# A change to a kernel

A Trainium2 kernel in Tile. Each change is traced through the code before it is run; then its result is given, and at the end why.

## The inputs

The reference program's inputs, by name, type and shape:

~~~text
L0_attn_x: float32 [2, 1024, 256]
L0_attn_Wq: float32 [256, 256]
L0_attn_bq: float32 [256]
L0_attn_Wk: float32 [256, 64]
L0_attn_bk: float32 [64]
L0_attn_Wv: float32 [256, 64]
L0_attn_bv: float32 [64]
L0_attn_Wo: float32 [256, 256]
L0_attn_bo: float32 [256]
L0_ffn_w_gate: int8 [256, 1024]
L0_ffn_w_up: int8 [256, 1024]
L0_ffn_w_down: int8 [1024, 256]
L0_ffn_s_gate: float32 [1024]
L0_ffn_s_up: float32 [1024]
L0_ffn_s_down: float32 [256]
L1_attn_Wq: float32 [256, 2048]
L1_attn_Wk: float32 [256, 2048]
L1_attn_Wv: float32 [256, 2048]
L1_attn_Wa: float32 [256, 16]
L1_attn_ba: float32 [16]
L1_attn_Wb: float32 [256, 16]
L1_attn_bb: float32 [16]
L1_attn_Wg: float32 [256, 2048]
L1_attn_Wo: float32 [2048, 256]
L1_attn_conv_q_w: float32 [2048, 1, 4]
L1_attn_conv_q_b: float32 [2048]
L1_attn_conv_k_w: float32 [2048, 1, 4]
L1_attn_conv_k_b: float32 [2048]
L1_attn_conv_v_w: float32 [2048, 1, 4]
L1_attn_conv_v_b: float32 [2048]
L1_attn_ln_w: float32 [128]
L1_attn_ln_b: float32 [128]
L1_ffn_up_weight: float32 [1024, 256]
L1_ffn_down_weight: float32 [256, 1024]
L1_ffn_up_scale: float32 [1024]
L1_ffn_down_scale: float32 [256]
L1_ffn_output_scale: float32 [1]
~~~

## The kernel

This version passes the check below. Parts that the changes do not touch are left out, as marked.

~~~python
from contextlib import ExitStack
from functools import partial
from itertools import chain
import numpy as np
import concourse.bass as bass
import concourse.tile as tile
from concourse import mybir
from concourse._compat import with_exitstack
F32 = mybir.dt.float32
F32R = mybir.dt.float32r
I8 = mybir.dt.int8
I32 = mybir.dt.int32
# ... lines 13 to 15 left out
PSUM = bass.MemoryType.PSUM
P = 128
B, T, E = 2, 1024, 256
# ... lines 19 to 25 left out
H, DK, KS = 16, 128, 4
SCALE = DK ** -0.5
HP = 2
NS = H // HP
HT = 512
HC = HT // P
# ... lines 32 to 34 left out
U = HP * HC
EPS = 1e-5
NEG = -1e30
def constants():
    i, j = np.arange(P)[:, None], np.arange(P)[None, :]
    ident = (i == j).astype(np.float32)
# ... lines 41 to 43 left out
    cosT = np.tile(np.concatenate([cos, cos], 1).T, (P // D, 1))
    sinT = np.tile(np.concatenate([-sin, sin], 1).T, (P // D, 1))
    causal = np.where(j <= i, 0.0, NEG).astype(np.float32)
    idl = np.broadcast_to(np.eye(SB, dtype=np.float32), (P, SB, SB))
    ib = np.tile(np.eye(BL, dtype=np.float32), (Q, 1))
    pat = np.zeros((P, G), np.float32)
    for g in range(G):
        pat[ROW * g + 3 * D : ROW * g + 3 * D + 2, g] = 1.0
    return {
# ... lines 53 to 55 left out
        "c_ident": ident,
        "c_rope": np.stack([cosT, sinT], axis=1),
        "c_mask": np.stack([ident, causal.T], axis=1),
    }
LEAD, SETTLE = 1.7, 0.28
SPLIT = 0.75
NEXT = 3
DELAY = 7
FSTEP = 3
GBUFS = 3
AHEAD = 4
# ... lines 67 to 75 stand in the diff
    def link(self, made):
        if self.strict and self.last is not None:
            self.tc.add_manual_dep(
                made.ins, self.last.ins.name,
                mybir.DependencyInfo(mybir.DependencyClass.NoSync, mybir.DependencyReason.DATA), reason="order",
            )
        self.last = made
        self.count += 1
        return made
def delta_rule(
    tc, a, w1d, xs, ident, load_tokens, store_tokens, mm3, sub_low, rsqrt, layernorm, open_pool, gx, gates, halves,
    before, out, up_scale, down_scale, te,
):
# ... lines 89 to 91 left out
    early = open_pool(left, "dearly", "left", 2)
    conv_pool = open_pool(left, "dconv", "left")
    x2 = open_pool(cols, "dx", "left", 2)
    pools = {}
    dram = left.enter_context(tc.tile_pool(name="ddram", bufs=2, space=bass.MemoryType.DRAM))
    ps_p = open_pool(left, "ps_p", "left", 2, PSUM)
    ps_m = open_pool(left, "ps_m", "left", 2, PSUM)
# ... lines 99 to 101 left out
        for name, bufs in (("c", 2), ("t", 1), ("l", 1)):
# ... lines 103 to 109 left out
    def bank(pool, tag, name):
        return pool.tile([P, HT], F32, name=name, tag=tag)
    def q4(t):
        return t.rearrange("p (c t) -> p c t", t=P)
    cw = load(a["conv_w"], [P, 3, H, KS], "cw")
    cb = load(a["conv_b"], [P, 3, H], "cb")
# ... lines 116 to 118 left out
    nc.vector.tensor_scalar(lnb, lnb, 0.5, None, ALU.mult)
    X = cst.tile([3 * BL, 2 * U, 2 * BL], F32, name="X", tag="X")
    nc.gpsimd.memset(X, 0.0)
    lo = cst.tile([P, 2 * U, BL], F32, name="lo", tag="lo")
    dt = cst.tile([P, 2 * U, BL], F32, name="dt", tag="dt")
# ... lines 124 to 126 left out
    halos = cst.tile([P, 3, H, KS - 1], F32, name="halos", tag="halos")
    ends = cst.tile([P, 3, H, KS - 1], F32, name="ends", tag="ends")
    def decay(hi, hd, which, tag):
        t = half_tile(early if tag == "da" else pools["w"], tag, 2)
        nc.sync.dma_start(out=t, in_=halves[hi]["dec"][which, hd].partition_broadcast(P))
        return t
    def weights(m, s):
        w = []
        for part in range(2):
            pool, name = pools["w"] if m == "g" else x2, f"w{m}{part}"
            t = pool.tile([P, 2, HP * P], F32R, name=name, tag=name, bufs=2 if m == "k" else 1)
            nc.sync.dma_start(
                out=t.bitcast(F32),
                in_=w1d[m, part][:, s * HP * P : (s + 1) * HP * P].rearrange("(k p) f -> p k f", p=P),
            )
# ... lines 142 to 148 stand in the diff
    def project(m, i, h):
        hi, s = place(i)
        if h == 0 and ("w" + m) not in st[i]:
            st[i]["w" + m] = weights(m, s)
        wh, wl = st[i]["w" + m]
        xh, xl = halves[hi]["xh"], halves[hi]["xl"]
        pp = bank(ps_p, "p", "pp")
        hs = slice(h * P, (h + 1) * P)
        for k in range(2):
            mm3(pp, wh[:, k, hs], wl[:, k, hs], xh[:, k, :], xl[:, k, :], k == 0, k == 1)
        return pp
    def carry(n):
        nc.gpsimd.memset(ends[:, n], 0.0)
        for d in range(1, KS):
            part = early.tile([P, H, KS - 1], F32, name="part", tag="tmp")
            w = cw[:, n, :, KS - 1 - d : KS - d].to_broadcast([P, H, d])
            nc.gpsimd.tensor_mul(part[:, :, 0:d], halos[:, n, :, KS - 1 - d :], w)
            nc.gpsimd.tensor_add(ends[:, n, :, 0:d], ends[:, n, :, 0:d], part[:, :, 0:d])
    def conv(m, i, h, bufs, pp):
# ... lines 168 to 212 stand in the diff
                te.link(nc.tensor.matmul(pkk[:, t], lhsT=k[:, t], rhs=k[:, t], start=True, stop=True))
            nc.vector.scalar_tensor_tensor(
# ... lines 215 to 221 stand in the diff
        else:
            st[i]["d1"] = st[i - 1]["d1"]
        for q in range(Q):
            r = slice(q * BL, (q + 1) * BL)
            nc.sync.dma_start(
                out=st[i]["d1"][q, n * U : (n + 1) * U].rearrange("u j t -> j u t"), in_=lt[r, :, r]
            )
    def split_block(i):
        t = early.tile([P, 2 * SB * SB], F32, name="ll", tag="ll", bufs=1)
        b = lambda n: t[:, n * SB * SB : (n + 1) * SB * SB].rearrange("p (j t) -> p j t", t=SB)
        return b(0), b(1), t
    def blocks(i, psum):
        NB = Q * 2 * U
        ll, tt, dd = split_block(i)
        d1 = st[i]["d1"]
        for h in range(2):
            r = slice(h * SB, (h + 1) * SB)
            nc.sync.dma_start(
                out=ll[h * NB : (h + 1) * NB], in_=d1.rearrange("q u j t -> (q u) j t")[:, r, r]
            )
        nc.sync.dma_start(out=tt.rearrange("p c r -> p (c r)"), in_=a["c_idl"])
        for q in range(Q):
# ... lines 244 to 249 stand in the diff
            n, m = j + 1, SB - 1 - j
            tmp = early.tile([P, 64], F32, name="tmp", tag="tmp")
            tm = tmp[:, 0 : n * m].rearrange("p (c r) -> p c r", r=m)
            nc.vector.tensor_mul(
# ... lines 254 to 260 stand in the diff
            out=d2_.rearrange("h q u c r -> (h q u) (c r)"), in_=tt.rearrange("p c r -> p (c r)")
        )
        for q in range(Q):
            for h in range(2):
                o = q * BL + h * SB
                nc.sync.dma_start(
                    out=dt[o : o + SB, :, h * SB : (h + 1) * SB], in_=d2_[h, q].rearrange("u c r -> c u r")
                )
# ... lines 269 to 275 stand in the diff
        with tc.high_priority():
# ... lines 277 to 300 stand in the diff
        p1 = bank(*psum, "p1").rearrange("p (u t) -> p u t", t=BL)
        with tc.high_priority():
# ... lines 303 to 389 stand in the diff
        for c in chunks:
            for h in range(HP):
                n = (c - c1) * HP + h
                oc, r1 = o[:, c, h, :], rs[:, n : n + 1]
                how = (NORM if i < last else NORM_LAST)[n]
                if how == "A":
                    nc.scalar.activation(oc, oc, AF.Identity, bias=nb[:, n : n + 1], scale=r1)
# ... lines 397 to 405 stand in the diff
            y = half_tile(pools["late"], "y", 1)[:, 0 : nc_ * P]
            nc.scalar.activation(pt, pt, AF.Identity, bias=lnb, scale=lnw)
            nc.vector.scalar_tensor_tensor(y, st[i]["gt", h][:, t1], 1.0, pt, ALU.add, ALU.mult)
            yh = pools["late"].tile([P, HT], F32R, name="yh", tag="yh", bufs=2)[:, 0 : nc_ * P]
            yl = pools["late"].tile([P, HT], F32R, name="yl", tag="yl", bufs=2)[:, 0 : nc_ * P]
# ... lines 411 to 418 stand in the diff
                    t = slice((c0 + c) * P, (c0 + c + 1) * P)
                    yh, yl = ys[h]
                    mm3(pf[:, c, :], yh[:, t], yl[:, t], wo[0][:, h, :], wo[1][:, h, :], h == 0, h == HP - 1)
            xc = x[:, c1 + c0 : c1 + c0 + 2, :]
            nc.vector.tensor_add(xc, pf, xc)
# ... lines 424 to 434 stand in the diff
        M = state[s] if hi % 2 else None
        wo = []
        for part in range(2):
            t = pools["late"].tile([P, HP, E], F32R, name=f"wo{part}", tag=f"wo{part}", bufs=1)
            nc.sync.dma_start(
                out=t.bitcast(F32),
# ... lines 441 to 448 stand in the diff
            for h in range(HP):
                r = slice(h * P, (h + 1) * P)
                te.link(nc.tensor.matmul(
                    pr[:, r], lhsT=st[i]["v", h][:, t], rhs=ident, start=True, stop=(M is None), is_transpose=True
                ))
# ... lines 454 to 468 stand in the diff
                keep = dict(tag="S", bufs=NS) if c == HC - 1 else dict(tag="M")
                Mn = pools["late"].tile([P, HP * P], F32, name="M", **keep)
                for h in range(HP):
                    r = slice(h * P, (h + 1) * P)
# ... lines 473 to 484 stand in the diff
                if M is not None:
                    te.link(nc.tensor.matmul(po[:, r], lhsT=st[i]["q", h][:, t], rhs=M[:, r], start=True, stop=False))
                te.link(nc.tensor.matmul(
                    po[:, r], lhsT=st[i]["at", h][:, t], rhs=wc[:, r], start=(M is None), stop=True
# ... lines 489 to 500 stand in the diff
        def ring(tag, shape, dtype=F32R, pool=early):
            bufs = {"k": 10, "at": 10, "lt": 5, "ll": 1, "tt": 1, "wq0": 1, "wq1": 1, "wv0": 1, "wv1": 1}.get(tag, 2)
            return pool.tile(shape, dtype, name="s" + tag, tag=tag, bufs=bufs)
        up = [ring("k", [P, HT]) for _ in range(4)]
        dn = [ring("at", [P, 2, E]) for _ in range(4)]
        for n in range(4):
            k, c = n // 2, n % 2 * HT
            raw = raws()
            nc.sync.dma_start(out=raw, in_=a["up"][k * P : (k + 1) * P, c : c + HT])
            nc.scalar.activation(up[n], raw, AF.Sign)
            yield 0
            raw = raws().rearrange("p (k e) -> p k e", e=E)
            nc.sync.dma_start(
                out=raw, in_=a["dn"][2 * n * P : (2 * n + 2) * P, :].rearrange("(k p) e -> p k e", p=P)
            )
            nc.scalar.activation(dn[n], raw, AF.Sign)
            yield 0
        parts = [ring("lt", [P, 2, HT]) for _ in range(3)]
        hs = [ring(tag, [P, HT], F32) for tag in ("ll", "tt")]
        places = []
        for tags in (("wk0", "wk0", "wk1", "wk1"), ("wq0", "wq1", "wv0", "wv1")):
            t = [ring(tag, [P, HT], F32R if n < 2 else F32, x2) for n, tag in enumerate(tags)]
            places.append((t[:2], t[2:]))
        ends = 2 * B - 1
        pieces = [(hi, 0, HC) for hi in range(ends)] + [(ends, c, HC // 2) for c in range(0, HC, HC // 2)]
        for j, (hi, c0, nc_) in enumerate(pieces):
            xl, ys = places[j % 2]
            xh = ring("x2h", [P, 2, HT], F32R, gx)
            w_ = slice(0, nc_ * P)
            if hi == ends:
                x = halves[hi]["x"]
            else:
                x = ring("x2l", [P, HC, E], F32, gx)
                nc.sync.dma_start(
                    out=x, in_=xs[hi * HT : (hi + 1) * HT, :].rearrange("(n p) e -> p n e", p=P)
                )
            for n in range(0, nc_, 2):
                if hi == ends:
                    while not halves[hi].get("done", 0) > c0 + n:
                        yield 0.5
                pt = bank(ps_p, "p", "pt").rearrange("p (k t) -> p k t", k=2)
                for k in range(2):
                    for i in range(2):
                        te.link(nc.tensor.transpose(
                            pt[:, k, i * P : (i + 1) * P], x[:, c0 + n + i, k * P : (k + 1) * P], ident
                        ))
                t = slice(n * P, (n + 2) * P)
                nc.scalar.copy(xh[:, :, t], pt)
                for k in range(2):
                    sub_low(nc.vector, xl[k][:, t], pt[:, k, :], xh[:, k, t])
                yield 0.5
            po = [bank(pools["l"], "l", "po")[:, w_], bank(ps_m, "m", "po")[:, w_]]
            for f in range(NF + 1):
                if f < NF:
                    ph = bank(ps_p, "p", "ph")[:, w_]
                    for k in range(2):
                        w = up[2 * k + f // 4][:, f % 4 * P : (f % 4 + 1) * P]
                        te.link(nc.tensor.matmul(ph, lhsT=w, rhs=xh[:, k, w_], start=(k == 0), stop=False))
                        te.link(nc.tensor.matmul(ph, lhsT=w, rhs=xl[k][:, w_], start=False, stop=(k == 1)))
                    h, (hh, hl) = hs[f % 2][:, w_], [parts[f % 3][:, i, w_] for i in range(2)]
                    nc.scalar.activation(h, ph, AF.Relu, scale=up_scale[:, f : f + 1])
                    nc.vector.tensor_copy(hh, h)
                    sub_low(nc.vector if f % 2 == 0 else nc.gpsimd, hl, h, hh)
                    yield 0.86 * nc_ / HC
                if f > 0:
                    g = f - 1
                    for d in range(2):
                        for i in range(2):
                            te.link(nc.tensor.matmul(
                                po[d], lhsT=dn[g // 2][:, g % 2, d * P : (d + 1) * P], rhs=parts[g % 3][:, i, w_],
                                start=(g == 0 and i == 0), stop=(g == NF - 1 and i == 1),
                            ))
                    yield 0.86 * nc_ / HC
            for d in range(2):
                nc.scalar.activation(ys[d][:, w_], po[d], AF.Copy, scale=down_scale[:, d : d + 1])
            for n in range(0, nc_, 2):
                pt = bank(ps_p, "p", "pt").rearrange("p (c e) -> p c e", e=E)
                for i in range(2):
                    for d in range(2):
                        t = slice((n + i) * P, (n + i + 1) * P)
                        te.link(nc.tensor.transpose(pt[:, i, d * P : (d + 1) * P], ys[d][:, t], ident))
                xc = x[:, c0 + n : c0 + n + 2, :]
                nc.vector.tensor_add(xc, pt, xc)
# ... lines 584 to 653 stand in the diff
def tile_two_layers(ctx: ExitStack, tc: tile.TileContext, a, out):
    nc = tc.nc
    te = InLine(tc)
    const = ctx.enter_context(tc.tile_pool(name="const", bufs=1))
    drams = ctx.enter_context(tc.tile_pool(name="drams", bufs=1, space=bass.MemoryType.DRAM))
    xs = drams.tile([B * T, E], F32, name="xs", tag="xs")
    def load(pool, src, shape, dtype=F32, name=None, eng=None):
        t = pool.tile(shape, dtype, name=name, tag=name)
# ... lines 662 to 669 left out
    ident = load(const, a["c_ident"], [P, P], name="ident")
    def load_tokens(pool, n, count, bufs=1, tag="xtok"):
        t = pool.tile([P, count, E], F32, name="xtok", tag=tag, bufs=bufs)
        nc.sync.dma_start(out=t, in_=xs[n * P : (n + count) * P, :].rearrange("(n p) e -> p n e", p=P))
        return t
    def store_tokens(dst, n, t):
        nc.sync.dma_start(out=dst[n * P : (n + t.shape[1]) * P, :].rearrange("(n p) e -> p n e", p=P), in_=t)
# ... lines 677 to 680 left out
        for _ in range(3):
# ... lines 682 to 690 left out
    def layernorm(pool, x, t0, n, tag="ln"):
# ... lines 692 to 708 left out
        te.link(nc.tensor.matmul(out, lhsT=lhi, rhs=rhi, start=k0, stop=False))
        te.link(nc.tensor.matmul(out, lhsT=lhi, rhs=rlo, start=False, stop=False))
        te.link(nc.tensor.matmul(out, lhsT=llo, rhs=rhi, start=False, stop=k1))
# ... lines 712 to 717 left out
    w1d = {}
    def split_weights(pool):
        for m in "kqvgo":
            for part in range(2):
                shape = [H * P, E] if m == "o" else [E, H * P]
                w1d[m, part] = drams.tile(shape, F32, name=f"w1{m}{part}", tag=f"w1{m}{part}")
# ... lines 724 to 746 left out
    def open_pool(group, name, side, bufs=1, space=bass.MemoryType.SB):
        return group.enter_context(tc.tile_pool(name=name, bufs=bufs, side=side, space=space))
    halves = [dict() for _ in range(2 * B)]
    def gates(hi, raw, psum):
# ... lines 751 to 754 left out
        ge = hv["ge"] = gx.tile([P, H, HC], F32, name="ge", tag="ge")
        dec = hv["dec"] = drams.tile([2, H, HT], F32, name=f"dec{hi}", tag=f"dec{hi}")
        bank = lambda name: psum[0].tile([P, HT], F32, name=name, tag=psum[1])
# ... lines 758 to 772 left out
        nc.scalar.activation(ab, pab, AF.Sigmoid, bias=bab)
# ... lines 774 to 787 left out
        dg = raw()[0:H, 0 : H * HC].rearrange("h (g c) -> h g c", c=HC)
# ... lines 789 to 793 left out
        te.link(nc.tensor.matmul(pe, lhsT=ones, rhs=dg.rearrange("h g c -> h (g c)"), start=True, stop=True))
# ... lines 795 to 797 left out
    gx = open_pool(ctx, "gx", "right", 2)
# ... lines 799 to 826 left out
        xl = gx.tile([P, 2, HT], F32R, name="x2l", tag="x2l")
# ... lines 828 to 878 left out
    def project(b, m, half, xs):
        xh, xl = xs
        c0, nr = m * P, (P, P, 64)[m]
        c = slice(half * 512, half * 512 + 512)
        tt = []
        pp = ps_s.tile([P, 2, 512], F32, name="pp", tag="s")
        for r in range(2):
            w0 = c0 + r * 320
            for k in range(2):
                n = P if r else nr
                mm3(pp[0:n, r, :], whi[:, k, w0 : w0 + n], wlo[:, k, w0 : w0 + n],
                    xh[:, k, :], xl[:, k, :], k == 0, k == 1)
            t = work.tile([P, 512], F32, name="t", tag="t", bufs=4)
            nc.vector.scalar_tensor_tensor(
                t[0:nr], pp[0:nr, r, :], bqk[0:nr, 2 * m + r : 2 * m + r + 1], rope[0:nr, r, c], ALU.add, ALU.mult
            )
            tt.append(t)
        if m == 2:
            if half == 0:
                pool, tag, bufs = (work2, "es", 4) if b == 0 else (work, "xf", 1)
                vts[b] = pool.tile([P, 2, 512], F32, name="vt", tag=tag, bufs=bufs)
            nc.scalar.activation(vts[b][:, half, :], pp[:, 1, :], AF.Identity, bias=bqk[:, 5:6])
        t = tt[0]
        eng = nc.vector if b == 0 and m != 1 else nc.gpsimd
        eng.tensor_add(t[0:nr], t[0:nr], tt[1][0:nr])
        hi = work.tile([P, 512], F32R, name="hi", tag="hi")
        lo = work.tile([P, 512], F32R, name="lo", tag="lo")
        nc.scalar.copy(hi[0:nr], t[0:nr])
        sub_low(eng, lo[0:nr], t[0:nr], hi[0:nr])
        hf, lf = hi.bitcast(F32), lo.bitcast(F32)
        if m < 2:
            for s, src in enumerate((hf, hf, lf)):
                nc.sync.dma_start(
                    out=qds[b][m][:, :, s * D : s * D + D, c].rearrange("k g r t -> (k g) r t"), in_=src
                )
        else:
            for s, src in enumerate((hf, lf, hf)):
                nc.sync.dma_start(out=kds[b][:, s * D : s * D + D, c], in_=src[0:64, :])
# ... lines 917 to 928 left out
        for c0 in range(0, T, T // nh):
# ... lines 930 to 1050 left out
    def layer_out(b, ih):
        for n in range(4 * ih, 4 * ih + 4):
            po = ps_e.tile([P, E], F32, name="po", tag="e")
            for k in range(2):
                te.link(nc.tensor.matmul(
                    po, lhsT=yTs[b, k][:, n * P : (n + 1) * P], rhs=wout["w"][:, k, :], start=(k == 0), stop=(k == 1)
# ... lines 1057 to 1060 left out
    def first_pass():
        for b in range(B):
# ... lines 1063 to 1069 left out
            for kv in range(HKV):
# ... lines 1071 to 1078 left out
                if b + 1 < B and kv >= NEXT:
# ... lines 1080 to 1082 left out
                    if n < 2:
                        if half == 0:
                            clear_rows(b + 1, n)
                        xs = xcols[b + 1][half]
# ... lines 1087 to 1095 left out
    def second_pass():
        late = []
# ... lines 1098 to 1114 left out
    def open_ffn(group):
        wfp = open_pool(group, "wffn", "right")
        tiles = []
# ... lines 1118 to 1130 left out
        def new(tag, shape, bufs, dtype=F32):
            return pool.tile(shape, dtype, name=tag, tag=tag, bufs=bufs)
        def block(n):
# ... lines 1134 to 1137 left out
            hs = []
            po = [ps_o.tile([P, E], F32, name="po", tag="o") for _ in range(2)]
            for f in range(NF + 2):
                if f < NF:
# ... lines 1142 to 1150 left out
                    h, hh, hl = (
# ... lines 1152 to 1182 left out
        def run(blocks):
            for n in blocks:
                yield from block(n)
        gpool = open_pool(gate_group, "graw", "right", GBUFS)
        def gate0():
            return gates(0, lambda t=F32: gpool.tile([P, HT], t, name="graw", tag="graw"), (ps_h, "h"))
# ... lines 1189 to 1222 left out
    for _ in part0:
# ... lines 1224 to 1226 left out
    def rest():
        yield from ffn0(range(TB, NT, 2))
        ffn_group.close()
        l0.close()
# ... lines 1231 to 1293 left out
~~~

## The check

Each version is built for the chip and then run in the instruction-level simulator with its race detector on. The run must end, and the outputs must be finite and agree with the reference within bounds. A version can fail by a data race, a semaphore race, a deadlock, NaN or inf, wrong values, a read of memory that it has not written, or a refusal by the build. The simulator fills memory that was never written with NaN and refuses most reads of bytes that still belong to an earlier tile. Tile gives a tile its slot at its first write; tiles of one tag take their slots in the order in which the code first writes them, while other ready work may be reordered; a deadlock over slots is found when the kernel is built.

## Change 1, to the kernel above

~~~diff
--- before.py
+++ after.py
@@ -67,9 +67,37 @@
 START = 29
 RAW = 4
 NORM, NORM_LAST = 'PDAPDAPD', 'DDADADAA'
-KEYS, OTHERS, FIRST_OTHERS, RECUR, RESTS, GATES, LEVELS, TAIL = 4.8, 10.8, 15.2, 9.6, 4.4, 3.1, 24.2, 1.7
-FFN0, FFN1, FFN1_LAST, FFN1_TAIL = 15.0, 2.0, 8.0, 1.0
-LEVEL_STEPS = 7.0, 1.5, 1.5, 3.0, 1.7, 2.7, 0.509, 2.908
+UNIT, GAP = 120, 10
+AT_ROWS, AT_QUERIES, AT_KC, AT_GATE, AT_SCORES = 1, 31, (42, 52), 61, (71, 81)
+AT_KEYS, AT_DECAY, AT_TRIANGLE = 91, 113, (131, 141, 146)
+AT_BLOCKS, BLOCK_STEP = (44, 52), 3.5
+AT_LEVELS = 43, 53, 73, 83, 103, 113, 132, 142
+AT_FINISH, AT_HALF = (41, 51, 101, 111), (10, 20, 40, 40)
+FFN0, FFN1, FFN1_LAST, FFN1_TAIL = 7.6, 15.0, 17.0, 40.0
+class Places:
+    def __init__(self, te):
+        self.te, self.streams, self.count, self.held = te, [], 0, 0
+    def add(self, gen, at, base=None, share=None, chain=False):
+        self.count += 1
+        self.streams.append([at, self.count, gen, at if base is None else base, share, chain])
+    def run(self, end, idle=()):
+        while True:
+            due = sorted(p for p in self.streams if p[0] < end)
+            if not due:
+                return
+            p = due[0]
+            if p[5] and self.te.count < self.held + 4:
+                p = next((o for o in due if not o[5] and o[0] < p[0] + 4 * GAP), p)
+            before = self.te.count
+            w = next(p[2], None)
+            if w is None:
+                self.streams.remove(p)
+            elif p[4]:
+                p[0] += w * UNIT / p[4]
+            else:
+                p[0] = max(p[0], p[3] + w)
+            if p[5] and self.te.count > before:
+                self.held = self.te.count
 class InLine:
     def __init__(self, tc):
         self.tc, self.strict, self.last, self.count = tc, False, None, 0
@@ -142,7 +170,7 @@
             w.append(t)
         return w
     st = [dict() for _ in range(B * 2 * NS)]
-    tails, state = [], [None] * NS
+    state, lines = [None] * NS, Places(te)
     last = B * 2 * NS - 1
     def place(i):
         return divmod(i, NS)
@@ -168,45 +196,48 @@
         hi, s = place(i)
         n, hd = "qkv".index(m), s * HP + h
         acc = half_tile(early if m == "k" else conv_pool, m, bufs)
-        nc.scalar.activation(
-            acc, pp, AF.Identity, bias=cb[:, n, hd : hd + 1], scale=cw[:, n, hd, KS - 1 : KS]
-        )
-        if hi % 2 == 0:
-            nc.scalar.copy(halos[:, n, hd, :], pp[:, HT - KS + 1 :])
-        for d in range(1, KS):
-            nc.vector.scalar_tensor_tensor(
-                acc[:, d:], pp[:, 0 : HT - d], cw[:, n, hd, KS - 1 - d : KS - d], acc[:, d:], ALU.mult, ALU.add
-            )
+        with tc.high_priority():
+            nc.scalar.activation(
+                acc, pp, AF.Identity, bias=cb[:, n, hd : hd + 1], scale=cw[:, n, hd, KS - 1 : KS]
+            )
+            if hi % 2 == 0:
+                nc.scalar.copy(halos[:, n, hd, :], pp[:, HT - KS + 1 :])
+            for d in range(1, KS):
+                nc.vector.scalar_tensor_tensor(
+                    acc[:, d:], pp[:, 0 : HT - d], cw[:, n, hd, KS - 1 - d : KS - d], acc[:, d:], ALU.mult, ALU.add
+                )
         if hi % 2:
             if s == 0 and h == 0:
                 carry(n)
             nc.vector.tensor_add(acc[:, 0 : KS - 1], acc[:, 0 : KS - 1], ends[:, n, hd, :])
         nc.scalar.activation(acc, acc, AF.Silu)
         st[i][m, h] = acc
-    def keys(i):
+    def keys(i, t0):
         hi, s = place(i)
         col = halves[hi]["col"]
-        lt = early.tile([P, U, P], F32, name="lt", tag="lt", bufs=5)
-        st[i]["lt"] = lt
-        nc.gpsimd.memset(lt[:, :, 0:1], 0.0)
-        dec = [decay(hi, s * HP + h, 0, "da") for h in range(HP)]
         pps = [project("k", i, h) for h in range(HP)]
         if i < last:
             st[i + 1]["wk"] = weights("k", place(i + 1)[1])
         for h in range(HP):
             conv("k", i, h, 10, pps[h])
-        yield 1.3 * HP
+        yield t0 + AT_DECAY - AT_KEYS
+        lt = early.tile([P, U, P], F32, name="lt", tag="lt", bufs=5)
+        st[i]["lt"] = lt
+        nc.gpsimd.memset(lt[:, :, 0:1], 0.0)
         for h in range(HP):
             hd = s * HP + h
+            dec = decay(hi, hd, 0, "da")
             d1 = early.tile([P, HC, P], F32, name="d1", tag="raw", bufs=RAW)
             nc.gpsimd.affine_select(
                 d1, col[:, :, hd].unsqueeze(2).to_broadcast([P, HC, P]),
                 pattern=[[0, HC], [1, P]], compare_op=ALU.is_equal, fill=0.0, base=0, channel_multiplier=-1,
             )
             e = half_tile(early, "at", 10)
-            nc.vector.tensor_tensor_scan(e, dec[h], d1.rearrange("p c t -> p (c t)"), 0.0, ALU.mult, ALU.add)
+            nc.vector.tensor_tensor_scan(e, dec, d1.rearrange("p c t -> p (c t)"), 0.0, ALU.mult, ALU.add)
             st[i]["at", h] = e
-            k = st[i]["k", h]
+        for h in range(HP):
+            yield t0 + AT_TRIANGLE[h] - AT_KEYS
+            e, k = st[i]["at", h], st[i]["k", h]
             pkk = bank(ps_m, "m", "pkk")
             for c in range(HC):
                 t = slice(c * P, (c + 1) * P)
@@ -215,7 +246,7 @@
                 lt[:, h * HC : (h + 1) * HC, 1:P], q4(pkk)[:, :, 1:P], SCALE, q4(e)[:, :, 0 : P - 1],
                 ALU.mult, ALU.mult,
             )
-            yield 1.1
+        yield t0 + AT_TRIANGLE[2] - AT_KEYS
         n = i % 2
         if n == 0:
             st[i]["d1"] = dram.tile([Q, 2 * U, BL, BL], F32, name="d1_", tag="d1_")
@@ -244,6 +275,7 @@
             nc.sync.dma_start(
                 out=lo[q * BL : q * BL + SB, :, SB:BL], in_=d1[q, :, 0:SB, SB:BL].rearrange("u j t -> j u t")
             )
+        yield AT_BLOCKS[1]
         wide = bank(*psum, "pi")[:, 0 : SB * SB].rearrange("p (c r) -> p c r", r=SB)
         nc.scalar.copy(wide, tt)
         for j in range(SB - 1):
@@ -254,7 +286,7 @@
                 tm, wide[:, 0:n, j : j + 1].to_broadcast([P, n, m]), ll[:, j : j + 1, j + 1 : SB].to_broadcast([P, n, m])
             )
             nc.vector.tensor_sub(wide[:, 0:n, j + 1 : SB], wide[:, 0:n, j + 1 : SB], tm)
-            yield 0.3
+            yield AT_BLOCKS[1] + BLOCK_STEP * (j + 1)
         nc.scalar.copy(tt, wide)
         d2_ = dram.tile([2, Q, 2 * U, SB, SB], F32, name="d2_", tag="d2_")
         nc.sync.dma_start(
@@ -269,7 +301,6 @@
         nc.vector.transpose(dd, dt.rearrange("p u t -> p (u t)"))
         st[i]["dd"] = dd.rearrange("p (u t) -> p u t", t=BL)
     def levels(i, psum):
-        yield LEVEL_STEPS[0]
         dd = st[i]["dd"]
         quarter = [slice(q * BL, (q + 1) * BL) for q in range(Q)]
         p0 = bank(*psum, "p0").rearrange("p (u t) -> p u t", t=BL)
@@ -277,24 +308,23 @@
             for v in range(2 * U):
                 for r in quarter:
                     te.link(nc.tensor.matmul(p0[r, v, :], lhsT=lo[r, v, :], rhs=dd[r, v, :], start=True, stop=True))
-        yield LEVEL_STEPS[1]
         n0 = early.tile([P, 2 * U, BL], F32, name="n0", tag="tt", bufs=1)
         nc.vector.scalar_tensor_tensor(
             n0, p0, -1.0, ib.unsqueeze(1).to_broadcast([P, 2 * U, BL]), ALU.mult, ALU.add
         )
+        yield AT_LEVELS[1]
         px = bank(*psum, "px").rearrange("p (u t) -> p u t", t=BL)
         with tc.high_priority():
             for v in range(2 * U):
                 for r in quarter:
                     te.link(nc.tensor.matmul(px[r, v, :], lhsT=dt[r, v, :], rhs=n0[r, v, :], start=True, stop=True))
-        yield LEVEL_STEPS[2]
         nc.scalar.copy(X[0 : 3 * BL, :, 0:BL], px[0 : 3 * BL])
         nc.scalar.copy(X[quarter[1], :, BL : 2 * BL], px[quarter[1]])
         nc.vector.transpose(dd.rearrange("p u t -> p (u t)"), px.rearrange("p u t -> p (u t)"))
         for n in range(2):
             for r in quarter:
                 nc.scalar.copy(st[i + n]["lt"][r, :, r], dd[r, n * U : (n + 1) * U])
-        yield LEVEL_STEPS[3]
+        yield AT_LEVELS[2]
         b0, b1, b2, b3 = [slice(q * BL, (q + 1) * BL) for q in range(Q)]
         A, Z = slice(0, 64), slice(64, 128)
         us = [(n * U + u, st[i + n]["lt"], u) for n in range(2) for u in range(U)]
@@ -303,87 +333,97 @@
             for v, lt, u in us:
                 te.link(nc.tensor.matmul(p1[b1, v, :], lhsT=lt[b0, u, b1], rhs=X[b0, v, 0:BL], start=True, stop=True))
                 te.link(nc.tensor.matmul(p1[b3, v, :], lhsT=lt[b2, u, b3], rhs=X[b2, v, 0:BL], start=True, stop=True))
-        yield LEVEL_STEPS[4]
         n1 = early.tile([P, 2 * U, BL], F32, name="n1", tag="tt", bufs=1)
         for r in (b1, b3):
             nc.scalar.activation(n1[r], p1[r], AF.Copy, scale=-1.0)
+        yield AT_LEVELS[3]
         p2 = bank(*psum, "p2").rearrange("p (u t) -> p u t", t=BL)
         with tc.high_priority():
             for v, lt, u in us:
                 te.link(nc.tensor.matmul(p2[b0, v, :], lhsT=n1[b1, v, :], rhs=lt[b1, u, b1], start=True, stop=True))
                 te.link(nc.tensor.matmul(p2[b1, v, :], lhsT=lt[b1, u, b1], rhs=n1[b1, v, :], start=True, stop=True))
                 te.link(nc.tensor.matmul(p2[b2, v, :], lhsT=n1[b3, v, :], rhs=lt[b3, u, b3], start=True, stop=True))
-        yield LEVEL_STEPS[5]
         nc.vector.tensor_copy(X[b1, :, 0:BL], p2[b1])
         for n in range(2):
             lt = st[i + n]["lt"]
             nc.scalar.copy(lt[b0, :, b1], p2[b0, n * U : (n + 1) * U])
             nc.scalar.copy(lt[b2, :, b3], p2[b2, n * U : (n + 1) * U])
         for n in range(2):
+            yield AT_LEVELS[4 + 2 * n]
             p3 = bank(*psum, "p3").rearrange("p (u t) -> p u t", t=64)
             with tc.high_priority():
                 for v, lt, u in us[n * U : (n + 1) * U]:
                     te.link(nc.tensor.matmul(p3[Z, u, :], lhsT=lt[A, u, Z], rhs=X[A, v, :], start=True, stop=True))
-            yield LEVEL_STEPS[6]
             n3 = early.tile([P, U, 64], F32, name="n3", tag="n3", bufs=1)
             nc.scalar.activation(n3[Z], p3[Z], AF.Copy, scale=-1.0)
+            yield AT_LEVELS[5 + 2 * n]
             p4 = bank(*psum, "p4").rearrange("p (u t) -> p u t", t=64)
             with tc.high_priority():
                 for v, lt, u in us[n * U : (n + 1) * U]:
                     te.link(nc.tensor.matmul(p4[A, u, :], lhsT=n3[Z, u, :], rhs=lt[Z, u, Z], start=True, stop=True))
             nc.scalar.copy(st[i + n]["lt"][A, :, Z], p4[A])
-            yield LEVEL_STEPS[7]
-    def others(i):
-        for m in "qv":
-            pps = [project(m, i, h) for h in range(HP)]
-            for h in range(HP):
-                conv(m, i, h, 4, pps[h])
-            yield 1.3 * HP
+    def pair(m, i):
+        pps = [project(m, i, h) for h in range(HP)]
         for h in range(HP):
-            e, k, q = st[i]["at", h], st[i]["k", h], st[i]["q", h]
-            pk = bank(ps_m, "m", "pk")
-            for c in range(HC):
-                t = slice(c * P, (c + 1) * P)
-                te.link(nc.tensor.transpose(pk[:, t], k[:, t], ident))
-            kc = conv_pool.tile([P, HC, P], F32, name="kc", tag="kc", bufs=4)
-            nc.vector.scalar_tensor_tensor(
-                kc, q4(pk), -SCALE, q4(e)[:, :, P - 1 : P].to_broadcast([P, HC, P]), ALU.mult, ALU.mult
-            )
-            st[i]["kc", h] = kc
-            pkq = bank(ps_m, "m", "pkq")
-            for c in range(HC):
-                t = slice(c * P, (c + 1) * P)
-                te.link(nc.tensor.matmul(pkq[:, t], lhsT=k[:, t], rhs=q[:, t], start=True, stop=True))
-            nc.vector.scalar_tensor_tensor(e, pkq, -SCALE, e, ALU.mult, ALU.mult)
-            yield 1.3
-    def rest_of(i):
+            conv(m, i, h, 4, pps[h])
+    def key_rows(i, h):
+        k, e = st[i]["k", h], st[i]["at", h]
+        pk = bank(ps_m, "m", "pk")
+        for c in range(HC):
+            t = slice(c * P, (c + 1) * P)
+            te.link(nc.tensor.transpose(pk[:, t], k[:, t], ident))
+        kc = conv_pool.tile([P, HC, P], F32, name="kc", tag="kc", bufs=4)
+        nc.vector.scalar_tensor_tensor(
+            kc, q4(pk), -SCALE, q4(e)[:, :, P - 1 : P].to_broadcast([P, HC, P]), ALU.mult, ALU.mult
+        )
+        st[i]["kc", h] = kc
+    def scores(i, h):
+        e, k, q = st[i]["at", h], st[i]["k", h], st[i]["q", h]
+        pkq = bank(ps_m, "m", "pkq")
+        for c in range(HC):
+            t = slice(c * P, (c + 1) * P)
+            te.link(nc.tensor.matmul(pkq[:, t], lhsT=k[:, t], rhs=q[:, t], start=True, stop=True))
+        nc.vector.scalar_tensor_tensor(e, pkq, -SCALE, e, ALU.mult, ALU.mult)
+    def decays(i):
         hi, s = place(i)
-        dec = [decay(hi, s * HP + h, 1, "dg") for h in range(HP)]
-        for h in range(HP):
-            q, k = st[i]["q", h], st[i]["k", h]
-            gs = dec[h]
-            nc.gpsimd.tensor_mul(q, q, gs)
-            nc.gpsimd.tensor_mul(q4(k)[:, :, 1:P], q4(k)[:, :, 1:P], q4(gs)[:, :, 0 : P - 1])
-            yield 0.2
+        st[i]["dg"] = [decay(hi, s * HP + h, 1, "dg") for h in range(HP)]
+    def decayed(i, h):
+        q, k, gs = st[i]["q", h], st[i]["k", h], st[i]["dg"][h]
+        nc.gpsimd.tensor_mul(q4(k)[:, :, 1:P], q4(k)[:, :, 1:P], q4(gs)[:, :, 0 : P - 1])
+        nc.gpsimd.tensor_mul(q, q, gs)
+    def gate(i):
         pps = [project("g", i, h) for h in range(HP)]
         for h in range(HP):
             g = half_tile(pools["late"], "gt", 5)
             nc.scalar.activation(g, pps[h], AF.Tanh, scale=0.5)
             st[i]["gt", h] = g
-        yield 1.3 * HP
-    def finish(i, wo, o, chunks):
+    def others(i):
+        pair("v", i)
+        yield AT_QUERIES
+        pair("q", i)
+        for h in range(HP):
+            yield AT_KC[h]
+            key_rows(i, h)
+        if i > 0:
+            yield AT_GATE
+            decays(i)
+            gate(i)
+        for h in range(HP):
+            yield AT_SCORES[h]
+            scores(i, h)
+            if i > 0:
+                decayed(i, h)
+    def rest_of_first():
+        decays(0)
+        for h in range(HP):
+            decayed(0, h)
+        yield AT_GATE
+        gate(0)
+    def finish(i, wo, o, m, chunks, places):
         hi, s = place(i)
-        if s == 0:
-            halves[hi]["x"] = load_tokens(pools["late"], hi * HC, HC)
         x = halves[hi]["x"]
         c1, nc_ = chunks[0], len(chunks)
         t1 = slice(c1 * P, (c1 + nc_) * P)
-        m = pools["late"].tile([P, HC * HP, 6], F32, name="om", tag="om")[:, 0 : nc_ * HP, :]
-        for c in chunks:
-            for h in range(HP):
-                st6 = pools["late"].tile([P, 6], F32, name="ost", tag="ost")
-                nc.vector.bn_stats(st6, o[:, c, h, :])
-                nc.vector.bn_aggr(m[:, (c - c1) * HP + h, 0:2], st6)
         rs, nb = m[:, :, 2], m[:, :, 3]
         rsqrt(rs, m[:, :, 1], m[:, :, 4], m[:, :, 5], EPS * SCALE * SCALE, nc.gpsimd if i < last else None)
         nc.vector.scalar_tensor_tensor(nb, m[:, :, 0], -1.0, rs, ALU.mult, ALU.mult)
@@ -397,9 +437,9 @@
                 else:
                     eng = nc.gpsimd if how == "P" else nc.vector
                     eng.tensor_scalar(oc, oc, m[:, n, 0:1], r1, ALU.subtract, ALU.mult)
-        yield 0
         ys = []
         for h in range(HP):
+            yield places[h]
             pt = bank(pools["t"], "t", "pt")[:, 0 : nc_ * P]
             for c in chunks:
                 te.link(nc.tensor.transpose(pt[:, (c - c1) * P : (c - c1 + 1) * P], o[:, c, h, :], ident))
@@ -411,8 +451,8 @@
             (nc.gpsimd.tensor_copy if i < last else nc.scalar.copy)(yh, y)
             sub_low(nc.gpsimd if i < last else nc.vector, yl, y, yh)
             ys.append((yh, yl))
-            yield 0.45 * nc_ / HC
         for c0 in range(0, nc_, 2):
+            yield places[2 + c0 // 2]
             pf = bank(pools["t"], "t", "pf").rearrange("p (c e) -> p c e", e=E)
             for c in range(2):
                 for h in range(HP):
@@ -424,11 +464,8 @@
             if s == NS - 1:
                 layernorm(gx, x, c1 + c0, 2)
                 halves[hi]["done"] = c1 + c0 + 2
-            yield 1.74
-        if s == NS - 1:
-            if hi < 2 * B - 1:
-                store_tokens(xs, hi * HC, x)
-            yield 0
+        if s == NS - 1 and hi < 2 * B - 1:
+            store_tokens(xs, hi * HC, x)
     def recur(i):
         hi, s = place(i)
         ge = halves[hi]["ge"]
@@ -441,8 +478,23 @@
                 in_=w1d["o", part][s * HP * P : (s + 1) * HP * P, :].rearrange("(h p) e -> p h e", p=P),
             )
             wo.append(t)
+        if s == 0:
+            halves[hi]["x"] = load_tokens(pools["late"], hi * HC, HC)
         lt = st[i]["lt"]
         o = pools["late"].tile([P, HC, HP, P], F32, name="o", tag="o")
+        m = pools["late"].tile([P, HC * HP, 6], F32, name="om", tag="om")
+        def moments(c):
+            for h in range(HP):
+                st6 = pools["late"].tile([P, 6], F32, name="ost", tag="ost")
+                nc.vector.bn_stats(st6, o[:, c, h, :])
+                nc.vector.bn_aggr(m[:, c * HP + h, 0:2], st6)
+            part = HC // 2 if i == last else HC
+            if c % part == part - 1:
+                chunks = range(c + 1 - part, c + 1)
+                at = i * UNIT + 3 * GAP * (c + 1) + 3
+                lines.add(finish(
+                    i, wo, o, m[:, chunks[0] * HP : (c + 1) * HP, :], chunks, AT_HALF if i == last else AT_FINISH
+                ), at, at if i == last else (i + 1) * UNIT)
         for c in range(HC):
             t = slice(c * P, (c + 1) * P)
             pr = bank(pools["c"], "c", "pr")
@@ -454,15 +506,20 @@
                 if M is not None:
                     te.link(nc.tensor.matmul(pr[:, r], lhsT=st[i]["k", h][:, t], rhs=M[:, r], start=False, stop=True))
             prs = pools["late"].tile([P, HP * P], F32, name="prs", tag="prs")
-            nc.scalar.copy(prs, pr[:, 0 : HP * P])
-            yield 0.9
+            with tc.high_priority():
+                nc.scalar.copy(prs, pr[:, 0 : HP * P])
+            if c:
+                yield 3 * GAP * c + 2
+                moments(c - 1)
+            yield 3 * GAP * c + GAP
             pw = bank(pools["c"], "c", "pw")
             for h in range(HP):
                 r = slice(h * P, (h + 1) * P)
                 te.link(nc.tensor.matmul(pw[:, r], lhsT=lt[:, h * HC + c, :], rhs=prs[:, r], start=True, stop=True))
             wc = pools["late"].tile([P, HP * P], F32, name="wc", tag="wc")
-            nc.scalar.copy(wc, pw[:, 0 : HP * P])
-            yield 0.9
+            with tc.high_priority():
+                nc.scalar.copy(wc, pw[:, 0 : HP * P])
+            yield 3 * GAP * c + 2 * GAP
             Mn = None
             if hi % 2 == 0 or c < HC - 1:
                 pm = bank(pools["c"], "c", "pm")
@@ -473,12 +530,13 @@
                     te.link(nc.tensor.matmul(pm[:, r], lhsT=st[i]["kc", h][:, c, :], rhs=wc[:, r], start=True, stop=True))
                 for h in range(HP):
                     r = slice(h * P, (h + 1) * P)
-                    if M is None:
-                        nc.vector.tensor_copy(Mn[:, r], pm[:, r])
-                    else:
-                        nc.vector.scalar_tensor_tensor(
-                            Mn[:, r], M[:, r], ge[:, s * HP + h, c : c + 1], pm[:, r], ALU.mult, ALU.add
-                        )
+                    with tc.high_priority():
+                        if M is None:
+                            nc.vector.tensor_copy(Mn[:, r], pm[:, r])
+                        else:
+                            nc.vector.scalar_tensor_tensor(
+                                Mn[:, r], M[:, r], ge[:, s * HP + h, c : c + 1], pm[:, r], ALU.mult, ALU.add
+                            )
             po = bank(pools["c"], "c", "po")
             for h in range(HP):
                 r = slice(h * P, (h + 1) * P)
@@ -489,12 +547,9 @@
                 ))
             nc.scalar.copy(o[:, c, :, :].rearrange("p h t -> p (h t)"), po[:, 0 : HP * P])
             M = Mn
-            if i == last and c in (HC // 2 - 1, HC - 1):
-                tails.append(finish(i, wo, o, range(c + 1 - HC // 2, c + 1)))
-            yield 0.6
+            yield 3 * GAP * (c + 1) + (2 if c == HC - 1 else 0)
         state[s] = M
-        if i < last:
-            tails.append(finish(i, wo, o, range(HC)))
+        moments(HC - 1)
     def raws(dtype=F32):
         return early.tile([P, KS - 1 + HT], dtype, name="raw", tag="raw", bufs=RAW)[:, 0:HT]
     def last_ffn():
@@ -584,70 +639,50 @@
                 layernorm(gx, x, c0 + n, 2, "lf")
                 store_tokens(out, hi * HC + c0 + n, xc)
                 yield 0.5
-    def rest():
-        while tails:
-            w = next(tails[0], None)
-            if w is None:
-                tails.pop(0)
-            else:
-                yield w
-    def merge(parts, aside=None, chain=None):
-        parts = [[g, w, 0.0, True] for g, w in parts]
-        if aside:
-            parts.append([*aside, 0.0, False])
-        held = None
-        if chain:
-            chain = [*chain, 0.0, True]
-            parts.append(chain)
-        while any(p[3] for p in parts):
-            free = [p for p in parts if not (p is chain and held is not None and te.count < held + 4)]
-            p = min(free or parts, key=lambda p: p[2] / p[1])
-            w = next(p[0], None)
-            if w is None:
-                parts.remove(p)
-            else:
-                p[2] += w
-            if p is chain:
-                held = te.count
     def drain(g):
         for _ in g:
             pass
     for i in range(-AHEAD, last + 1):
         te.strict = i >= 0
+        t = i * UNIT
         if i == -2:
             drain(blocks(0, (ps_m, "m")))
             drain(before)
         if i == -1:
-            merge([(keys(3), KEYS)])
+            drain(keys(3, 0))
             drain(levels(0, (ps_m, "m")))
             open_late()
-        n = i + AHEAD - 1
-        parts = []
-        if n % 2 == 1 and 3 <= n <= last:
-            drain(blocks(n - 1, (pools["l"], "l")))
-        if n % 2 == 0 and 4 <= n <= last + 1:
-            parts.append((levels(n - 2, (pools["l"], "l")), LEVELS))
-        if i != -1 and i + AHEAD <= last:
-            parts.append((keys(i + AHEAD), KEYS))
+        if i < -1:
+            lines.add(keys(i + AHEAD, 0), t)
+        elif i >= 0 and i + AHEAD <= last:
+            lines.add(keys(i + AHEAD, AT_KEYS), t + AT_KEYS, t)
         if i == -2:
-            parts.append((others(0), FIRST_OTHERS))
-        elif 0 <= i + 1 <= last:
-            parts.append((rest_of(0) if i == -1 else chain(others(i + 1), rest_of(i + 1)), OTHERS))
-        if i >= 0 and tails:
-            parts.append((rest(), RESTS))
+            lines.add(others(0), t)
+        elif i == -1:
+            lines.add(rest_of_first(), t)
+        elif 0 <= i < last:
+            lines.add(others(i + 1), t + AT_ROWS, t)
+        if i >= 0:
+            lines.add(recur(i), t, chain=True)
+            if i % 2 == 0 and i + 2 <= last:
+                lines.add(blocks(i + 2, (pools["l"], "l")), t + AT_BLOCKS[0], t)
+            if i % 2 == 1 and i + 1 <= last:
+                lines.add(levels(i + 1, (pools["l"], "l")), t + AT_LEVELS[0], t)
         hi, s = place(i + AHEAD + 1)
         if s == 0 and 0 < hi < 2 * B:
-            parts.append((gates(hi, raws, (ps_m, "m")), GATES))
+            lines.add(gates(hi, raws, (ps_m, "m")), t, share=3.1)
+        if i == -AHEAD:
+            lines.add(before, t, share=FFN0)
         if i == START:
-            ffn1 = last_ffn()
-        aside = None
-        if i < -1:
-            aside = before, FFN0
-        elif i >= START:
-            aside = ffn1, FFN1_LAST if i == last else FFN1
-        merge(parts, aside, (recur(i), RECUR) if i >= 0 else None)
-    merge([(rest(), TAIL)], (ffn1, FFN1_TAIL))
-    drain(ffn1)
+            lines.add(last_ffn(), t, share=FFN1)
+        for p in lines.streams:
+            if i == last and p[4] == FFN1:
+                p[4] = FFN1_LAST
+        lines.run(t + UNIT)
+    for p in lines.streams:
+        if p[4]:
+            p[4] = FFN1_TAIL
+    lines.run(np.inf)
     for g in (outer, right, cols, left):
         g.close()
 @with_exitstack
~~~

### Trace

1. Hunks in order.
 - Constants: pacing weights become places on a UNIT=120 line; `FFN1` goes from 2.0 to 15.0. New class `Places`.
 - `conv`: `high_priority` round the same operations.
 - `keys`: `lt`, `dec` and `e` are made later, with yields at places.
 - `blocks`, `levels`: yields become places; bank `(pools["l"], "l")` and tags `ll`, `tt`, `n3` are unchanged.
 - `others` and `rest_of` are split into `pair`, `key_rows`, `scores`, `decays`, `decayed`, `gate`.
 - `finish`, `recur`: `om` and the moments move into `recur`, and `finish` is added as a stream.
 - Main loop: `merge` is replaced by `lines.run`; `last_ffn` is added at `START` with `share=FFN1`.

2. `Places` by itself. The sort key starts with `[at, count, ...]`, and `count` is unique, so generators are never compared. A share stream moves by `w * UNIT / share`; others move to `p[3] + w`. `before` is drained at i=-2 while still listed; the next `next(p[2], None)` gives None and removes it. This closes.

3. Does every tile exist in `st` before it is read?
 - `others(i+1)` runs in unit i, its last place is 81, and `lines.run(t + UNIT)` completes it before `recur(i+1)` begins.
 - `keys(i+4)` has base t and places 91, 113, 131, 141, 146, so its `d1` DMA falls at +26 of unit i+1.
 - `blocks(i+2)` (even i) starts at 44 and needs `keys(i+3)`, begun in unit i-1 and over at +26.
 - `levels(i+1)` (odd i) needs `dd` from the preceding even unit, then writes `lt` of i+1 at 113 and of i+2 at 142, which is +22 of the next unit, before `recur(i+2)`.
 Closed by those places.

4. Ring counts.
 - `at` has 10 slots: i..i+4 times two heads is 10. Even if the chain's hold lets `keys` at 113 pass the recurrence at 110, all ten fit.
 - `lt` has 5 slots: i..i+4 is 5.
 - `kc`, bufs 4: units i and i+1 make 4.
 - `gt`, bufs 5: head 1 of i-1 is read at 51, `gate(i+1)` writes at 61, so 4 are live.
 These fit.

5. `om` and `recur`'s tail. The last resume of `recur(i)` comes at (i+1)*120+2 and runs `moments(3)`, which adds `finish(i)` at (i+1)*120+3. There `rs`, `nb` and the normalisation are issued before its first yield. The next unit's first write to `om` is `moments(0)` at +32. `state[s] = M` is set at +2 of the next unit, but that unit reads another s; the same s comes back 8 units later. No fault.

6. `wo`, bufs=1: `wo(i)` is loaded at the start of unit i, while `finish(i-1)` reads `wo(i-1)` at places 101 and 111. The load waits, but the `pf` matmuls at 101 and 111 do not depend on it. It closes.

7. `last_ffn` against `levels(30)`. START=29 and last=31. At i=29, i is odd and i+1=30 ≤ 31, so `levels(30)` enters at t+43, with later places 53, 73, 83, 103, 113, 132, 142. `last_ffn` enters at t with share 15, so one unit of w is 120/15 = 8 places.
 - Eight `yield 0` leave it at t.
 - Two `yield 0.5` (n=0, 2) bring it to t+8.
 - f=0 is issued at t+8 (0.86*8 = 6.88), f=1 at about t+14.9, and the first `po` matmuls at about t+21.8.
 - `up[2k + f // 4]` over k<2 with four `up` tiles gives NF=8, so about 14 more yields of 6.88 follow. The last `po` matmul falls near t+118.
 The chain's look-ahead could only move non-chain streams forward, and the order at t+22 against t+43 stays with `last_ffn` ahead.

8. Can `p0` obtain its bank? `("l", 1)` gives pool `l` one buffer, and both `bank(pools["l"], "l", "po")` and `bank(*psum, "p0")` use tag `l`. `po[0]` is first written at t+21.8 and released only after the `ys` activation past t+118. The `p0` matmuls at t+43 must wait for that release. In `link`, `self.strict` (set for i >= 0) makes every TensorE instruction depend on the previous one, so the remaining `po` matmuls come after the `p0` matmuls. Each waits for the other.

9. SBUF tags of the same pair. `hs = [ring(tag, ...) for tag in ("ll", "tt")]` has bufs 1 each.
 - `hs[0]` (`ll`) is written at f=0, t+8, but `ll` still holds `dd` of `blocks(30)`, which `levels(30)` reads as `rhs=dd[r, v, :]` at t+43 and later. `hh` copies from `hs[0]`, and the `po` matmuls at t+21.8 read `parts[0]`. These precede the `p0` matmuls in the strict order, while `hs[0]`'s slot needs those `p0` matmuls done. This cycle is met even before step 8's.
 - `hs[1]` (`tt`) is first written at about t+14.9 and lives through the whole feed-forward; `n0` on tag `tt` comes after it at t+43 and cannot get the slot.

10. Is this resolved in the passing code? There, weight 2.0 over unit 29 spent 0.5+0.5+0.86+0.86 = 2.72, so the generator stopped after f=1's `ph`. No `po` matmul was issued before `levels(30)` had ended, and f=1 came at ratio 1.86/2 = 0.93, late in the unit. The overlap therefore comes from 15.0 with levels from 43 to 142.

11. Remaining places: `gates` at share 3.1 starts at i=3, 11, 19, and its sum of yields is in lines left out. The `high_priority` blocks change no operands, and no new operand takes an illegal engine or memory.

12. Weighing: steps 8 and 9 give cycles of slot waits and strict TensorE order that no schedule can avoid, since tiles of one tag take slots in code order. No earlier data or semaphore fault was found. The forecast is a deadlock over slots, reported while the kernel is built, in unit 29.

Verdict before the run: it deadlocks (chance of passing: 4 in 100).

### Result

The version deadlocked.

~~~text
DeadlockException: Deadlock detected!
Tile sx2l_25754 (needed by I-25755, InstDMACopy from kernel.py::589) is waiting for a slot of tag 'x2l' of pool 'gx' (bufs=2); all of that tag's slots are held by sx2l_24938, x2l_19321.
Tile wg0_25967 (needed by I-25968, InstDMACopy from kernel.py::166) is waiting for a slot of tag 'wg0' (without tag= or offset=, a tile's tag is its name) of pool 'dw' (bufs=1); all of that tag's slots are held by wg0_25356.
Tile wg1_25969 (needed by I-25970, InstDMACopy from kernel.py::166) is waiting for a slot of tag 'wg1' (without tag= or offset=, a tile's tag is its name) of pool 'dw' (bufs=1); all of that tag's slots are held by wg1_25358.
Tile dg_25963 (needed by I-25964, InstDMACopy from kernel.py::159) is waiting for a slot of tag 'dg' (without tag= or offset=, a tile's tag is its name) of pool 'dw' (bufs=2); all of that tag's slots are held by dg_25352, dg_25354.
Tile wo0_24948 (needed by I-24949, InstDMACopy from kernel.py::476) is waiting for a slot of tag 'wo0' (without tag= or offset=, a tile's tag is its name) of pool 'dlate' (bufs=1); all of that tag's slots are held by wo0_24472.
Tile wo1_24950 (needed by I-24951, InstDMACopy from kernel.py::476) is waiting for a slot of tag 'wo1' (without tag= or offset=, a tile's tag is its name) of pool 'dlate' (bufs=1); all of that tag's slots are held by wo1_24474.
Tile sll_24927 (needed by I-25038, InstActivation from kernel.py::616) is waiting for a slot of tag 'll' of pool 'dearly' (bufs=1); all of that tag's slots are held by ll_24670.
If the tiles on a line above must be live at the same time, raise bufs= for their tag or give some of them another tag.
  line 1325, in kernel: with tile.TileContext(nc, schedule_with_timeline_sim=True) as tc:
~~~

## Trying a fix

Steps 8 and 9 found it: `sll_24927` waits on `ll_24670`, held for `levels(30)`. The same slip recurs in unit 31: `AT_HALF` places `finish(31)`'s `pf` at 103, ahead of `finish(30)`'s at 111, whose `wo` and `yh` slots it needs. Both streams move later.

~~~diff
--- before.py
+++ after.py
@@ -73,5 +73,5 @@
 AT_BLOCKS, BLOCK_STEP = (44, 52), 3.5
 AT_LEVELS = 43, 53, 73, 83, 103, 113, 132, 142
-AT_FINISH, AT_HALF = (41, 51, 101, 111), (10, 20, 40, 40)
+AT_FINISH, AT_HALF = (41, 51, 101, 111), (50, 60, 70, 70)
 FFN0, FFN1, FFN1_LAST, FFN1_TAIL = 7.6, 15.0, 17.0, 40.0
 class Places:
@@ -675,5 +675,5 @@
             lines.add(before, t, share=FFN0)
         if i == START:
-            lines.add(last_ffn(), t, share=FFN1)
+            lines.add(last_ffn(), t + AT_LEVELS[-1], share=FFN1)
         for p in lines.streams:
             if i == last and p[4] == FFN1:
~~~

From 142, `hs` and `po` come after every `levels(30)` use of `ll`, `tt` and bank `l`; three `parts` fit beside two live `lt`. Piece 1 starts after `others(31)` has used `wq` and `wv`. The half `finish` starts its transposes at 113, after 111, so `y`, `yh`, `wo` and bank `t` are free in order. Space is unchanged. A race or another fault hidden by the failed build remains possible. Chance of passing: 77 in 100.

The patched version passed the check.

The run confirms that the two edits together build and pass every check; the patched version was not run on a chip. The patch cures the fault for the check. It gives up the overlap of the feed-forward's TensorE work with unit 29 and the first 22 places of unit 30. `AT_HALF` also moves the first transposes of the second half of `finish(31)` from 133 to 173, which the 111 does not require. Neither edit was tested alone.

## Why change 1 failed

The deciding rule comes from `link` and the one-slot tags: once `te.strict` fixes TensorE order, every matmul that an old tile's release waits for, be it through another engine's read, must precede the first matmul that depends on the tile that takes its slot. Before the change, weight 2.0 kept the first `po` matmuls behind `levels(30)`. The waits on `wo0`, `wo1`, `wg0`, `wg1`, `dg` and `sx2l` are likely downstream.

On a chip. The build stops while the instructions are being ordered, so no program exists and nothing reaches a chip.

The trace in hindsight. The forecast of the trace was right; step 9 decided it, and the message bears out its `ll` cycle. Step 8's bank cycle and the `tt` cycle were not run alone; the later start removes both.
Step 7, "The last `po` matmul falls near t+118": 8 + 15·6.88 gives about t+111; t+118 is `ys`.
Step 10, "the generator stopped after f=1's `ph`": not quite. Once the other parts end, the old `merge` still holds the chain back until four more TensorE instructions are issued, so it resumes the feed-forward once more, for the first four `po` matmuls, after `levels(30)` has ended; the step's conclusion stands.
Step 6, "It closes": false in unit 31. There `finish(31)` reads `wo(31)` at 63+40 = +103, before `finish(30)` frees the slot at +111. This was not run alone; in the patched version that read comes at 63+70 = +133.
Step 4, "i..i+4 is 5": the unit-29 count is `lt` of 29 to 31 plus three `parts`, six for five slots. This was not run alone either; in the patched version `parts` is first written in unit 30, beside `lt` of 30 and 31, five in all.

To carry over. When TensorE order is made strict and a stream is given a new pace, list every tag the stream shares with others and check that every matmul that the release of the old tile waits for, directly or through another engine, precedes in that order the first matmul that depends on the tile that takes its slot, in the last units too.
